# A change to a kernel

A Trainium2 kernel in raw Bass. Each change is traced through the code before it is run; then its result is given, and at the end why.

## The inputs

From the reference program:

~~~python
kernel_name = 'mk_decoder_postln_d1_seqx_r2_e2dfc6'
~~~

The reference program's inputs, by name, type and shape:

~~~text
x: float32 [2, 2048, 512]
ctx_1024: float32 [2, 77, 512]
mask_Bx1x1xS2_ff0: float32 [2, 1, 1, 77]
L0_attn_Wqkv: float32 [1536, 512]
L0_attn_Wout: float32 [512, 512]
L0_attn_bout: float32 [512]
L0_xattn_Wq: float32 [512, 512]
L0_xattn_bq: float32 [512]
L0_xattn_Wk: float32 [512, 512]
L0_xattn_bk: float32 [512]
L0_xattn_Wv: float32 [512, 512]
L0_xattn_bv: float32 [512]
L0_xattn_Wo: float32 [512, 512]
L0_xattn_bo: float32 [512]
L0_ffn_w1: float32 [8, 512, 256]
L0_ffn_b1: float32 [8, 256]
L0_ffn_w2: float32 [8, 256, 512]
L0_ffn_b2: float32 [8, 512]
L0_ffn_centroids: float32 [8, 512]
L0_ffn_w_route: float32 [8, 512]
~~~

## The kernel

This version passes the check below. Parts that the changes do not touch are left out, as marked.

~~~python
from contextlib import ExitStack
import concourse.bass as bass
from concourse import mybir
F32, F16, BF16 = mybir.dt.float32, mybir.dt.float16, mybir.dt.bfloat16
ALU, ACT, AX = mybir.AluOpType, mybir.ActivationFunctionType, mybir.AxisListType
B, T, D, H, DH = 2, 2048, 512, 16, 32
S2 = 77
E, DE = 8, 256
N = B * T
P = 128
KT = D // P
HG = P // DH
NG = H // HG
CH = 512
NC = N // CH
CPB = T // CH
TT = CH // P
FT = E * DE // P
EPS = 1e-5
NEG = -1e9
XS = 32.0
WS = 512.0
UN = 1.0 / (XS * WS)
QK = XS * XS
MASKED = -1e30
TERMS = ((0, 0), (1, 0), (0, 1))
class Count:
    def __init__(self, nc, stack, name, per):
        self.sem, self.per = stack.enter_context(nc.semaphore(name)), per
    def lead(self, engine, made=0):
        engine.sem_inc(self.sem, self.per - made)
    def at(self, lap, k):
        return (lap + 1) * self.per + k + 1
def sems(nc, stack, name, n):
    return [stack.enter_context(nc.semaphore(f"{name}{s}")) for s in range(n)]
# ... lines 36 to 41 left out
def project(nc, S, xT, wqkvT, ctxT, wk, wv, woutT, wq, wo, w1, w2, centroids, routeT, smalls, bk, bv, b2,
# ... lines 43 to 45 left out
    NB, NQ, NV, NU = 8, 4, 2, 2
    RAWS = 2
    KVC = B * S2
    half = lambda t: t.rearrange("p t n -> p (t n)")
# ... lines 50 to 55 left out
    NP = len(pieces)
# ... lines 57 to 60 left out
    ITEMS = []
# ... lines 62 to 69 left out
        who = "act" if ITEMS[n][0] == "key" else "dve"
        return who, sum(("act" if kind == "key" else "dve") == who for kind, _, _ in ITEMS[:n + 1])
    with ExitStack() as stack:
        sb = lambda *a: stack.enter_context(nc.sbuf_tensor(*a))
        sem = lambda name: stack.enter_context(nc.semaphore(name))
# ... lines 75 to 89 left out
        b2_raw, b2_lo = sb("b2_raw", [3 * DH, D], F32), sb("b2_lo", [3 * DH, D], F16)
# ... lines 91 to 102 left out
        prod_ready, hi_ready, dve_took, act_took = (sem(n) for n in (
            "prod_ready", "hi_ready", "dve_took", "act_took"))
        piece_hi, piece_lo = sem("piece_hi"), sem("piece_lo")
        b2_loaded, b2_ready = sem("b2_loaded"), sem("b2_ready")
        consts, squared, norm_ready, cent_ready, route_ready = (sem(n) for n in (
            "consts", "squared", "norm_ready", "cent_ready", "route_ready"))
# ... lines 109 to 240 left out
        def _(dve):
# ... lines 242 to 259 left out
            for u in range(NC):
# ... lines 261 to 269 left out
                for j in range(TT):
# ... lines 271 to 273 left out
                        dve.wait_ge(v_stored[k % NV], 16 * (k // NV))
                    nc.vector.tensor_scalar(v_out[:, k % NV], prod[:, n % NB], UN, None, ALU.mult).then_inc(dve_took, 1)
                if u == 1:
                    dve.wait_ge(squared, 1)
# ... lines 278 to 286 stand in the diff
                    dve.wait_ge(consts, 4)
                    nc.vector.tensor_copy(S["ident16"][:], S["ident"][:]).then_inc(b2_ready, 1)
                if u == 2:
                    dve.wait_ge(norm_ready, 1)
                    nc.vector.tensor_scalar(cent[:], cent[:], cent_rn[:], None, ALU.mult).then_inc(cent_ready, 1)
# ... lines 292 to 305 left out
                    nc.vector.tensor_scalar(S["route_p"][0][:], route_raw[:], WS, None,
                                            ALU.mult).then_inc(route_ready, 1)
                    dve.wait_ge(route_ready, 1)
                    nc.vector.scalar_tensor_tensor(S["route_p"][1][:], route_raw[:], WS, S["route_p"][0][:], ALU.mult,
                                                   ALU.subtract).then_inc(route_ready, 1)
        @block.tensor
        def _(pe):
            def product(n):
                if n >= NB:
                    who, count = taken(n - NB)
                    pe.wait_ge(act_took if who == "act" else dve_took, count)
                return prod[:, n % NB]
# ... lines 318 to 355 left out
def self_attention(nc, S, x_rows, q_parts, k_parts, v_rows, o_parts, inv_rows):
# ... lines 357 to 372 left out
    ADDS = [n for tiles in POOLED for n in tiles[1:]]
    NP = 5
# ... lines 375 to 389 left out
    SCALE = DH ** -0.5 / QK
# ... lines 391 to 412 left out
        lead = 0.0
# ... lines 414 to 457 left out
    with ExitStack() as stack:
        sb = lambda *a: stack.enter_context(nc.sbuf_tensor(*a))
# ... lines 460 to 467 left out
        ident = sb("ident_bf", [P, P], BF16)
# ... lines 469 to 485 left out
        made, const_ready, factors_ready = (stack.enter_context(nc.semaphore(s)) for s in
# ... lines 487 to 498 left out
        added = Count(nc, stack, "added", 2 * len(ADDS))
# ... lines 500 to 504 left out
        scaled = Count(nc, stack, "scaled", 2 * CPB)
# ... lines 506 to 803 left out
                aux(0, n)
            pe.wait_ge(factors_ready, 2)
            laps(pe, step)
def load_rows(sp, S, x_rows, o_parts, n):
# ... lines 808 to 819 stand in the diff
    AT_O = AT_PV + (HG + 1) * NG
    AT_TURN = [AT_PV + max(g * (HG + 1) - 1, 0) for g in range(NG)]
# ... lines 822 to 844 stand in the diff
    def turned(g):
        return W["work"][0:S2, g % 2].rearrange("p (h n) -> p h n", h=HG)
    def nth(uses, k):
        return uses[:k].count(uses[k])
    with ExitStack() as stack:
        sb = lambda *a: stack.enter_context(nc.sbuf_tensor(*a))
# ... lines 851 to 853 left out
        stats3, agg3, rstd3 = sb("stats3", [P, TT, 6], F32), sb("agg3", [P, TT, 2], F32), sb("rstd3", [P, TT], F32)
        smax, ssum = sb("smax", [P, TT, H], F32), sb("ssum", [P, TT, H], F32)
        square, rnorm = sb("square", [P, TT], F32), sb("rnorm", [P, TT], F32)
        logit, weight = sb("logit", [P, TT, E], F32), sb("weight", [P, TT, E], F32)
# ... lines 858 to 865 stand in the diff
            return Count(nc, stack, name, 2 * per)
        def sem(name):
            return stack.enter_context(nc.semaphore(name))
        x_loaded, oT_loaded, kv_loaded = S["x_loaded"], S["oT_loaded"], sem("kv_loaded")
        stored = sems(nc, stack, "stored", 2)
        w_loaded, cleared = sem("expert_w_loaded"), sem("cleared")
        c_ready = count("c_ready", NUSE)
        act_read = count("act_read", USES.count("act"))
        dve_read = count("dve_read", USES.count("dve"))
        hi_ready = count("hi_ready", TT + NG + TT)
        biased = count("biased", 2)
        summed, spread, varied = count("summed", 2 * TT), count("spread", 2 * TT), count("varied", 2)
# ... lines 878 to 892 stand in the diff
        def at(c, i, u, k):
# ... lines 894 to 899 stand in the diff
            def slot(i, u, with_chain=True, with_experts=True):
                for n, stage in enumerate(STAGES):
                    if with_chain:
                        chain(i, u, stage)
                    if with_experts and experts:
                        for f in range(FROM[n], FROM[n] + FILL[n]):
                            experts(i, u, f, *UNITS[f])
                if with_experts and finish:
                    finish(i, u)
            return slot
        def run(engine, slot, weights_used=False):
            slot(-1, 1, with_experts=False)
            if weights_used:
                engine.wait_ge(w_loaded, 16 * len(weights))
            with engine.Fori(0, LOOPED) as i:
                slot(i, 0)
                slot(i, 1)
            slot(LOOPED, 0)
            slot(LOOPED, 1, with_chain=False)
        def lead(engine, chain_counts, expert_counts):
            for c in chain_counts:
                c.lead(engine, made=c.per // 2)
            for c in expert_counts:
                c.lead(engine)
        @block.sync
        def _(sp):
# ... lines 926 to 932 left out
            def load_next(i, u):
                sp.wait_ge(dve_read.sem, at(dve_read, i, u, nth(USES, AT_O + TT - 1)))
                load_rows(sp, S, x_rows, o_parts, chunk(i, u) + 1)
                load_context(chunk(i, u) + 1)
            def store(i, u):
# ... lines 938 to 960 stand in the diff
            def root(var, c, width):
                nc.gpsimd.tensor_tensor(var, var, power[:, 0:width], ALU.pow).then_inc(c.sem, 1)
            def chain(i, u, stage):
                if stage == "out":
                    pool.wait_ge(x_loaded, 16 * (chunk(i, u) + 1))
                    add_row(W["bout_bc"], biased)
                    pool.wait_ge(varied.sem, at(varied, i, u, 0))
# ... lines 968 to 971 left out
                elif stage.startswith("scores"):
                    at_end = int(stage[-1])
                    for j in ([at_end - 1] if at_end else []) + ([at_end] if at_end == TT - 1 else []):
                        pool.wait_ge(inverted.sem, at(inverted, i, u, j))
                        nc.gpsimd.tensor_tensor(soft[:, j], soft[:, j], ssum[:, j, :].rearrange(
                            "p (h a) -> p h a", a=1).broadcast_to([P, H, S2]), ALU.mult).then_inc(probs_ready.sem, 1)
                elif stage == "out2":
                    pool.wait_ge(varied.sem, at(varied, i, u, 1))
                    root(rstd[:], rooted, TT)
                elif stage == "route":
                    pool.wait_ge(square_held.sem, at(square_held, i, u, 0))
                    nc.gpsimd.tensor_tensor(rnorm[:], square[:], power[:, 0:TT], ALU.pow).then_inc(norm_rooted.sem, 1)
# ... lines 984 to 1000 stand in the diff
                                             ACT.Copy, scale=XS).then_inc(hi_ready.sem, 1)
                elif stage == "query":
                    for o in range(KT):
                        bank = wait_product(i, u, AT_Q + o)
                        nc.scalar.activation(xq[:, o], bank, ACT.Identity, bias=W["bq_sb"][:, o:o + 1],
# ... lines 1006 to 1016 stand in the diff
                        bank = wait_product(i, u, AT_TURN[g] + h)
                        nc.scalar.activation(turned(g)[:, h], bank[0:S2], ACT.Copy).then_inc(act_read.sem, 1)
                elif stage.startswith("pv"):
                    g = int(stage[-1])
                    bank = wait_product(i, u, AT_VAL[g])
                    nc.scalar.activation(oT[:, 0, g], bank, ACT.Copy, scale=XS).then_inc(hi_ready.sem, 1)
                elif stage == "route":
                    for j in range(TT):
                        act.wait_ge(normed.sem, at(normed, i, u, TT + j))
                        nc.scalar.activation(soft[:].rearrange("p j h s -> p (j h s)")[:, j * D:(j + 1) * D],
                                             x2[p][:, j], ACT.Square,
                                             accum_out=square[:, j:j + 1]).then_inc(squared.sem, 1)
# ... lines 1029 to 1053 stand in the diff
                return cps[:, (u * NUSE + k) % CB]
            def lo_part(i, u, k, hi_index, dst, hi):
                bank = cps[:, (u * NUSE + k) % CB]
                if len(dst.shape) == 3:
                    bank = bank.rearrange("p (t n) -> p t n", t=KT)
                dve.wait_ge(hi_ready.sem, at(hi_ready, i, u, hi_index))
                nc.vector.scalar_tensor_tensor(dst, bank, XS, hi, ALU.mult, ALU.subtract).then_inc(dve_read.sem, 1)
            def spreads(rows, st, ag, rs, c, i, u, which, source, k0):
                c_sum, c_spread, c_var, _, _ = c
                for j in range(TT):
                    if j > 0:
                        dve.wait_ge(c_sum.sem, at(c_sum, i, u, which * TT + j - 1))
                    dve.wait_ge(source.sem, at(source, i, u, k0 + j))
                    nc.vector.bn_stats(st[:, j], rows[:, j]).then_inc(c_sum.sem, 1)
                    if j > 0:
                        nc.vector.bn_aggr(ag[:, j - 1], st[:, j - 1]).then_inc(c_spread.sem, 1)
                dve.wait_ge(c_sum.sem, at(c_sum, i, u, which * TT + TT - 1))
                dve.wait_ge(c_spread.sem, at(c_spread, i, u, which * TT + TT - 2))
                nc.vector.tensor_scalar(rs[:, 0:TT - 1], ag[:, 0:TT - 1, 1], EPS, None, ALU.add)
                nc.vector.bn_aggr(ag[:, TT - 1], st[:, TT - 1]).then_inc(c_spread.sem, 1)
                dve.wait_ge(c_spread.sem, at(c_spread, i, u, which * TT + TT - 1))
                nc.vector.tensor_scalar(rs[:, TT - 1:TT], ag[:, TT - 1:TT, 1], EPS, None,
                                        ALU.add).then_inc(c_var.sem, 1)
# ... lines 1077 to 1083 left out
            def softmax_start(i, u, j):
                for h in range(HG):
                    bank = wait_product(i, u, AT_S + j * HG + h)
                    nc.vector.scalar_tensor_tensor(
                        soft[:, j].rearrange("p (g h) s -> p g h s", h=HG)[:, :, h],
                        bank[:, 0:NG * S2].rearrange("p (g s) -> p g s", g=NG), SCALE,
                        mask_sb[:].rearrange("p (a s) -> p a s", a=1).broadcast_to([P, NG, S2]), ALU.mult,
                        ALU.add).then_inc(dve_read.sem, 1)
# ... lines 1092 to 1100 stand in the diff
                if stage == "out":
                    dve.wait_ge(biased.sem, at(biased, i, u, 0))
                    for j in range(TT):
                        bank = wait_product(i, u, AT_OUT + j)
                        nc.vector.scalar_tensor_tensor(x1[:, j], bank, UN, x1[:, j], ALU.mult,
                                                       ALU.add).then_inc(dve_read.sem, 1)
# ... lines 1107 to 1109 left out
                elif stage == "turn1":
                    for j in range(TT):
                        cols = slice(j * P, (j + 1) * P)
# ... lines 1113 to 1127 left out
                elif stage == "out2":
                    dve.wait_ge(biased.sem, at(biased, i, u, 1))
                    dve.wait_ge(stored[p], stored_at(i + u))
                    for j in range(TT):
                        bank = wait_product(i, u, AT_O + j)
                        nc.vector.scalar_tensor_tensor(x2[p][:, j], bank, UN, x1[:, j], ALU.mult,
                                                       ALU.add).then_inc(dve_read.sem, 1)
                    spreads(x2[p], stats, agg, rstd, chain_norm, i, u, 1, dve_read, nth(USES, AT_O))
                elif stage == "norm2":
                    norm(x2[p], agg, rstd, chain_norm, i, u, 1)
# ... lines 1138 to 1163 stand in the diff
                                                ALU.is_ge).then_inc(routed.sem, 1)
                    dve.wait_ge(routed.sem, at(routed, i, u, 7))
                    nc.vector.tensor_tensor(logit[:], logit[:], top[:, :, 0:1].broadcast_to([P, TT, E]),
                                            ALU.subtract).then_inc(routed.sem, 1)
                elif stage == "gate":
                    dve.wait_ge(gate_exped.sem, at(gate_exped, i, u, 0))
                    nc.vector.tensor_tensor(weight[:], weight[:], chosen[:], ALU.mult).then_inc(routed.sem, 1)
                    dve.wait_ge(routed.sem, at(routed, i, u, 9))
                    nc.vector.reduce_sum(gsum[:], weight[:], AX.X).then_inc(routed.sem, 1)
                    dve.wait_ge(routed.sem, at(routed, i, u, 10))
                    nc.vector.reciprocal(gsum[:], gsum[:]).then_inc(routed.sem, 1)
                    dve.wait_ge(routed.sem, at(routed, i, u, 11))
# ... lines 1176 to 1211 stand in the diff
        def _(pe):
            lead(pe, (c_ready,), (f_ready,))
            def chain_bank(i, u, k):
                if k >= CB:
                    who = USES[k - CB]
                    c, n = (act_read if who == "act" else dve_read), nth(USES, k - CB)
                else:
                    who = USES[NUSE + k - CB]
                    c = act_read if who == "act" else dve_read
                    n = nth(USES, NUSE + k - CB) - c.per // 2
# ... lines 1222 to 1232 stand in the diff
                    last = nc.tensor.matmul(bank, lhs(a, t), rhs(b, t), start=(n == 0), stop=(n == len(steps) - 1))
                return last
            def chain(i, u, stage):
                p = parity(u)
                if stage in ("out", "out2"):
                    if stage == "out":
                        pe.wait_ge(oT_loaded, 16 * (chunk(i, u) + 1))
                        k0, w = AT_OUT, W["wout_p"]
                    else:
                        pe.wait_ge(dve_read.sem, at(dve_read, i, u, nth(USES, AT_O - 1)))
                        k0, w = AT_O, W["wo_p"]
# ... lines 1244 to 1247 left out
                elif stage in ("turn1", "turn2"):
                    k0, src, done = (AT_T1, x1, 0) if stage == "turn1" else (AT_T2, x2[p], TT)
# ... lines 1250 to 1262 left out
                elif stage.startswith("scores"):
# ... lines 1264 to 1268 left out
                    for g in range(NG):
                        for h, bank in enumerate(banks):
                            rows = slice(h * DH, (h + 1) * DH)
                            last = nc.tensor.matmul(bank[:, g * S2:(g + 1) * S2], xq[rows, g, j * P:(j + 1) * P],
# ... lines 1273 to 1275 left out
                elif stage.startswith("probs"):
                    g = int(stage[-1])
                    pe.wait_ge(probs_ready.sem, at(probs_ready, i, u, TT - 1))
                    for h in range(HG):
                        bank = chain_bank(i, u, AT_TURN[g] + h)
                        for j in range(TT):
                            last = nc.tensor.transpose(bank[0:S2, j * P:(j + 1) * P], soft[:, j, g * HG + h], ident[:])
                        last.then_inc(c_ready.sem, 1)
                elif stage.startswith("pv"):
                    g = int(stage[-1])
                    bank = chain_bank(i, u, AT_VAL[g])
                    pe.wait_ge(act_read.sem, at(act_read, i, u, nth(USES, AT_TURN[g] + HG - 1)))
                    for h in range(HG):
                        f = (g * HG + h) * DH
                        last = nc.tensor.matmul(bank[h * DH:(h + 1) * DH], vals[:, f:f + DH], turned(g)[:, h],
                                                start=True, stop=True)
# ... lines 1292 to 1325 stand in the diff
    dram = lambda name, shape, dt: nc.dram_tensor(name, shape, dt).ap()
    q_parts, k_parts, o_parts = (dram(n, [2, D, N], F16) for n in ("q_parts", "k_parts", "o_parts"))
    v_rows = dram("v_rows", [N, D], F32)
# ... lines 1329 to 1334 stand in the diff
                  (S["bq_sb"][:], bq), (S["b1_sb"][:], b1)]
# ... lines 1336 to 1342 stand in the diff
                            ("power", [P, H], F32), ("bout_bc", [P, D], F32), ("bo_bc", [P, D], F32),
                            ("bq_sb", [P, KT], F32), ("b1_sb", [P, FT], F32), ("b2_parts", [3 * DH, D], F16), ("ident16", [P, P], F16)):
        S[name] = stack.enter_context(nc.sbuf_tensor("keep_" + name, shape, dt))
    for name, shape in (("wout_p", [P, KT, D]), ("wq_p", [P, KT, D]), ("wo_p", [P, KT, D]),
                        ("route_p", [P, KT, 2 * E])):
        S[name] = [stack.enter_context(nc.sbuf_tensor(f"{name}_{s}", shape, F16)) for s in ("hi", "lo")]
# ... lines 1349 to 1355 stand in the diff
            W[name] = stack.enter_context(nc.sbuf_tensor(name, shape, dt))
# ... lines 1357 to 1372 stand in the diff
def kernel(**inputs):
    import numpy as np
    import concourse.bacc as bacc
    from concourse.bass_utils import run_bass_kernel_spmd
    a = {k: np.asarray(inputs[k]) for k in _INPUTS}
    arrays = {
        "x_rows": a["x"].reshape(N, D), "xT": a["x"].reshape(N, D).T, "ctxT": a["ctx_1024"].reshape(B * S2, D).T,
        "mask": a["mask_Bx1x1xS2_ff0"], "wqkvT": a["L0_attn_Wqkv"].T, "woutT": a["L0_attn_Wout"].T,
        "bout": a["L0_attn_bout"], "wq": a["L0_xattn_Wq"], "bq": a["L0_xattn_bq"].reshape(KT, P).T,
        "wk": a["L0_xattn_Wk"], "bk": a["L0_xattn_bk"].reshape(KT, P).T, "wv": a["L0_xattn_Wv"],
        "bv": a["L0_xattn_bv"], "wo": a["L0_xattn_Wo"],
        "bo": a["L0_xattn_bo"], "w1": a["L0_ffn_w1"], "b1": a["L0_ffn_b1"].reshape(FT, P).T, "w2": a["L0_ffn_w2"],
# ... lines 1385 to 1391 stand in the diff
    r = run_bass_kernel_spmd(nc, [{f"{k}_in": v for k, v in arrays.items()}], core_ids=[0])
    return r.results[0]["out"].reshape(B, T, D)
~~~

## The check

Each version is built for the chip and then run in the instruction-level simulator with its race detector on. The run must end, and the outputs must be finite and agree with the reference within bounds. A version can fail by a data race, a semaphore race, a deadlock, NaN or inf, wrong values, a read of memory that it has not written, or a refusal by the build. The simulator fills memory that was never written with NaN and refuses most reads of bytes that still belong to an earlier tile.

## Change 1, to the kernel above

~~~diff
--- before.py
+++ after.py
@@ -278,9 +278,9 @@
                     nc.vector.tensor_scalar(cent_ss[:], cent_ss[:], 1e-24, None, ALU.max).then_inc(squared, 1)
                 if u == 3:
                     dve.wait_ge(b2_loaded, 48)
-                    nc.vector.tensor_scalar(S["b2_parts"][:], b2_raw[:], XS, None, ALU.mult).then_inc(b2_ready, 1)
+                    nc.vector.tensor_scalar(S["b2_parts"][:], b2_raw[:], WS, None, ALU.mult).then_inc(b2_ready, 1)
                     dve.wait_ge(b2_ready, 1)
-                    nc.vector.scalar_tensor_tensor(b2_lo[:], b2_raw[:], XS, S["b2_parts"][:], ALU.mult,
+                    nc.vector.scalar_tensor_tensor(b2_lo[:], b2_raw[:], WS, S["b2_parts"][:], ALU.mult,
                                                    ALU.subtract).then_inc(b2_ready, 1)
                     dve.wait_ge(b2_ready, 2)
                     nc.vector.tensor_copy(S["b2_parts"][DH:2 * DH], b2_lo[DH:2 * DH]).then_inc(b2_ready, 1)
@@ -808,12 +808,12 @@
     rows = bass.ds(n * CH, CH)
     sp.dma_start(S["x1"][:], x_rows[rows, :].rearrange("(j p) d -> p j d", p=P)).then_inc(S["x_loaded"], 16)
     sp.dma_start(S["oT"][:], o_parts[:, :, rows].rearrange("s (t p) n -> p s t n", p=P)).then_inc(S["oT_loaded"], 16)
-def chains(nc, W, S, weights, x_rows, o_parts, mask, k_ctx, v_ctx, out):
+def chains(nc, W, S, weights, x_rows, o_parts, mask, k_ctx, v_ctx, gate_rows, out):
     SCALE = DH ** -0.5
     GS = XS
     USES = (["dve"] * TT + ["dve"] * TT + ["act"] * KT + ["dve"] * (TT * HG)
             + ["act"] * HG + (["act"] * HG + ["dve"]) * (NG - 1) + ["dve"] + ["dve"] * TT + ["dve"] * TT
-            + ["dve"] + ["act"])
+            + ["dve"] * 2)
     AT_OUT, AT_T1, AT_Q = 0, TT, 2 * TT
     AT_S = AT_Q + KT
     AT_PV = AT_S + TT * HG
@@ -822,23 +822,29 @@
     AT_VAL = [AT_TURN[g + 1] + HG for g in range(NG - 1)] + [AT_O - 1]
     AT_T2 = AT_O + TT
     AT_R = AT_T2 + TT
-    AT_G = AT_R + 1
     NUSE, CB, FB = len(USES), 4, 4
-    UNITS = []
-    for e in range(E + 1):
-        UNITS += [("hidden", e, n) for n in range(2) if e < E]
-        UNITS += [("bias", 0, j) for j in range(TT) if e == 1] + [("expert", e - 1, j) for j in range(TT) if e > 0]
+    UNITS = [("hidden", 0, n) for n in range(2)] + [("turn", 0, r) for r in range(2)]
+    UNITS += [("hidden", 0, n) for n in range(2, FT)]
+    UNITS += [("out", q, j) for j in range(TT) for q in range(KT)]
     NUNIT = len(UNITS)
-    F_USES = ["act" if kind == "hidden" else "dve" for kind, _, _ in UNITS]
-    assert 2 * NUSE % CB == 0 and 2 * NUNIT % FB == 0
-    PLAN = [("out", 1), ("norm1", 2), ("turn1", 4), ("query", 1), ("scores0", 3), ("scores1", 6), ("scores2", 6),
-            ("scores3", 6), ("probs0", 0), ("probs1", 1), ("pv0", 1), ("probs2", 0), ("pv1", 1), ("probs3", 0),
-            ("pv2", 3), ("pv3", 1), ("out2", 6), ("norm2", 3), ("turn2", 2), ("route", 5), ("gate", 0)]
+    F_AT, F_USES = [], []
+    for kind, q, _ in UNITS:
+        F_USES += [] if kind == "out" and q else ["dve" if kind == "out" else "act"]
+        F_AT.append(len(F_USES) - 1)
+    NF = len(F_USES)
+    H_AT = [F_AT[UNITS.index(("hidden", 0, n))] for n in range(FT)]
+    T_AT = [F_AT[UNITS.index(("turn", 0, r))] for r in range(2)]
+    assert NUSE % 2 == 0 and 2 * NUSE % CB == 0 and 2 * NF % FB == 0
+    PLAN = [("out", 1), ("norm1", 4), ("turn1", 1), ("query", 0), ("scores0", 2), ("scores1", 4), ("scores2", 4),
+            ("scores3", 4), ("probs0", 0), ("probs1", 1), ("pv0", 1), ("probs2", 0), ("pv1", 1), ("probs3", 0),
+            ("pv2", 1), ("pv3", 1), ("out2", 4), ("norm2", 2), ("turn2", 1), ("route", 2), ("gate", 0)]
     STAGES, FILL = zip(*PLAN)
     assert sum(FILL) == NUNIT
     FROM = [sum(FILL[:n]) for n in range(len(FILL))]
     LOOPED = (NC - 2) // 2
-    x1, x2, x2T, oT, soft, hT, hidden = (W[k] for k in ("x1", "x2", "x2T", "oT", "soft", "hT", "hidden"))
+    assert FROM[STAGES.index("turn2")] > UNITS.index(("hidden", 0, FT - 1))
+    x1, x2, x2T, oT, soft, hT, hidden, gate_bc = (
+        W[k] for k in ("x1", "x2", "x2T", "oT", "soft", "hT", "hidden", "gate_bc"))
     x1T = W["work"][:, 0].bitcast(F16).rearrange("p (s t n) -> p s t n", s=2, t=KT)
     xq = W["work"][:, 1].rearrange("p (t n) -> p t n", t=KT)
     ident, power = W["ident"], W["power"]
@@ -858,8 +864,7 @@
         top, chosen, gsum = sb("top", [P, TT, 8], F32), sb("chosen", [P, TT, E], F32), sb("gsum", [P, TT], F32)
         gates = sb("gates", [P, TT, E], F32)
         gate_parts = sb("gate_parts", [P, TT, 3, DH], F16)
-        gates_un = [sb(f"gates_un{a}", [P, TT, E], F32) for a in range(2)]
-        gT = [sb(f"gT{a}", [3 * DH, TT, P], F16) for a in range(2)]
+        gT, gT_rows = sb("gT", [3 * DH, TT, P], F16), sb("gT_rows", [E, CH], F32)
         cps = stack.enter_context(nc.psum_tensor("cps", [P, CB, CH], F32))
         fps = stack.enter_context(nc.psum_tensor("fps", [P, FB, CH], F32))
         def count(name, per):
@@ -878,15 +883,16 @@
         rooted = count("rooted", 2)
         normed = count("normed", 2 * TT)
         masked = count("masked", 1)
-        smaxed, negated, exped = count("smaxed", TT), count("negated", TT), count("exped", TT)
-        inverted, probs_ready = count("inverted", TT), count("probs_ready", TT)
+        smaxed, shifted, exped = count("smaxed", TT), count("shifted", TT), count("exped", TT)
+        ssummed, inverted, probs_ready = count("ssummed", TT), count("inverted", TT), count("probs_ready", TT)
         squared, square_held, norm_rooted = count("squared", TT), count("square_held", 1), count("norm_rooted", 1)
         routed = count("routed", 15)
-        gate_exped, gated = count("gate_exped", 1), count("gated", 1)
-        f_ready = count("f_ready", NUNIT)
-        gelu_done = count("gelu_done", 2 * E)
-        h_hi, h_lo = count("h_hi", 2 * E), count("h_lo", 2 * E)
-        added = count("acc_added", TT * (E + 1))
+        gate_exped = count("gate_exped", 1)
+        f_ready = count("f_ready", NF)
+        f_act_read, added = count("f_act_read", F_USES.count("act")), count("acc_added", TT)
+        gates_stored, gates_spread = sem("gates_stored"), sems(nc, stack, "gates_spread", 2)
+        scaled = count("scaled", FT)
+        h_hi, h_lo = count("h_hi", FT), count("h_lo", FT)
         summed3, spread3, varied3 = count("summed3", TT), count("spread3", TT), count("varied3", 1)
         rooted3, normed3 = count("rooted3", 1), count("normed3", TT)
         block = stack.enter_context(nc.Block())
@@ -894,6 +900,10 @@
             return c.at(i, u * (c.per // 2) + k)
         def chunk(i, u):
             return 2 * i + u + 1
+        def late_tile(kind, q, n):
+            if kind == "hidden":
+                return n - 1
+            return FT - 1 if (kind, q, n) == ("out", 0, 0) else -1
         def parity(u):
             return 1 - u
         def program(chain, experts=None, finish=None):
@@ -938,23 +948,32 @@
                 sp.wait_ge(normed3.sem, at(normed3, i, u, TT - 1))
                 sp.dma_start(out[bass.ds((chunk(i, u) - 1) * CH, CH), :].rearrange("(j p) d -> p j d", p=P),
                              x2[u][:]).then_inc(stored[u], 16)
+            def spread_gates(i, u):
+                sp.wait_ge(f_act_read.sem, at(f_act_read, i, u, nth(F_USES, T_AT[1])))
+                sp.dma_start(gate_rows[u], gT_rows[:]).then_inc(gates_stored, 16)
+                sp.wait_ge(gates_stored, 16 * (2 * i + u + 1))
+                for e in range(E):
+                    sp.wait_ge(scaled.sem, at(scaled, i, u, 2 * (e - 2) + 1))
+                    sp.dma_start(gate_bc[:, e % 2], gate_rows[u, e].partition_broadcast(P)).then_inc(
+                        gates_spread[e % 2], 16)
             start_stored(sp, stored)
             load_context(0)
             for dst, src in weights:
                 sp.dma_start(dst, src).then_inc(w_loaded, 16)
             load_next(-1, 1)
-            with sp.Fori(0, LOOPED) as i:
-                for u in range(2):
-                    load_next(i, u)
-                    store(i, u)
-            store(LOOPED, 0)
+            for n in range(NC):
+                spread_gates(n // 2, n % 2)
+                if n > 0:
+                    store((n - 1) // 2, (n - 1) % 2)
+                if n < NC - 2:
+                    load_next(n // 2, n % 2)
             store(LOOPED, 1)
             for s in stored:
                 sp.wait_ge(s, stored_at(NC // 2))
         @block.gpsimd
         def _(pool):
             nc.gpsimd.memset(gate_parts[:], 0.0).then_inc(cleared, 1)
-            lead(pool, (biased, rooted, probs_ready, norm_rooted), (rooted3,))
+            lead(pool, (biased, rooted, probs_ready, norm_rooted), (rooted3, scaled))
             def add_row(row, c):
                 nc.gpsimd.tensor_tensor(x1[:], x1[:], row[:].rearrange("p (a n) -> p a n", a=1).broadcast_to(
                     [P, TT, D]), ALU.add).then_inc(c.sem, 1)
@@ -984,17 +1003,24 @@
             def finish(i, u):
                 pool.wait_ge(varied3.sem, at(varied3, i, u, 0))
                 root(rstd3[:], rooted3, TT)
-            run(pool, program(chain, finish=finish))
+            def experts(i, u, f, kind, q, n):
+                if kind == "hidden":
+                    e = n // 2
+                    pool.wait_ge(gates_spread[e % 2], 16 * (E // 2 * (2 * i + u) + e // 2 + 1))
+                    pool.wait_ge(f_act_read.sem, at(f_act_read, i, u, nth(F_USES, H_AT[n])))
+                    nc.gpsimd.tensor_tensor(hidden[:, n % 4], hidden[:, n % 4], gate_bc[:, e % 2],
+                                            ALU.mult).then_inc(scaled.sem, 1)
+            run(pool, program(chain, experts, finish))
         @block.scalar
         def _(act):
-            lead(act, (act_read, hi_ready, exped, squared, gate_exped), (gelu_done, h_hi))
+            lead(act, (act_read, hi_ready, exped, squared, gate_exped), (f_act_read, h_hi))
             def wait_product(i, u, k):
                 act.wait_ge(c_ready.sem, at(c_ready, i, u, k))
                 return cps[:, (u * NUSE + k) % CB]
             def chain(i, u, stage):
                 p = parity(u)
                 if stage in ("turn1", "turn2"):
-                    k0, dst = (AT_T1, x1T) if stage == "turn1" else (AT_T2, x2T[p])
+                    k0, dst = (AT_T1, x1T) if stage == "turn1" else (AT_T2, x2T)
                     for j in range(TT):
                         bank = wait_product(i, u, k0 + j)
                         nc.scalar.activation(dst[:, 0, :, j * P:(j + 1) * P], bank.rearrange("p (t n) -> p t n", t=KT),
@@ -1006,11 +1032,8 @@
                                              scale=UN).then_inc(act_read.sem, 1)
                 elif stage.startswith("scores"):
                     j = int(stage[-1])
-                    act.wait_ge(negated.sem, at(negated, i, u, j))
-                    for h in range(H):
-                        last = nc.scalar.activation(soft[:, j, h], soft[:, j, h], ACT.Exp, bias=smax[:, j, h:h + 1],
-                                                    accum_out=ssum[:, j, h:h + 1])
-                    last.then_inc(exped.sem, 1)
+                    act.wait_ge(shifted.sem, at(shifted, i, u, j))
+                    nc.scalar.activation(soft[:, j], soft[:, j], ACT.Exp).then_inc(exped.sem, 1)
                 elif stage.startswith("probs"):
                     g = int(stage[-1])
                     for h in range(HG):
@@ -1029,25 +1052,28 @@
                 elif stage == "gate":
                     act.wait_ge(routed.sem, at(routed, i, u, 8))
                     nc.scalar.activation(weight[:], logit[:], ACT.Exp).then_inc(gate_exped.sem, 1)
-                    bank = wait_product(i, u, AT_G)
-                    nc.scalar.activation(gT[p][:], bank[0:3 * DH].rearrange("e (j n) -> e j n", j=TT),
-                                         ACT.Copy).then_inc(act_read.sem, 1)
-            def experts(i, u, f, kind, e, j):
-                if kind == "hidden":
-                    n = 2 * e + j
-                    act.wait_ge(f_ready.sem, at(f_ready, i, u, f))
-                    act.wait_ge(h_lo.sem, at(h_lo, i, u, n - 2))
-                    nc.scalar.activation(hidden[:, n % 2], fps[:, (u * NUNIT + f) % FB], ACT.Gelu,
-                                         bias=W["b1_sb"][:, n:n + 1], scale=UN).then_inc(gelu_done.sem, 1)
-                    act.wait_ge(gelu_done.sem, at(gelu_done, i, u, n))
-                    if j == 0:
-                        act.wait_ge(f_ready.sem, at(f_ready, i, u, UNITS.index(("expert", e - 2, TT - 1)) if e >= 2
-                                                    else UNITS.index(("expert", E + e - 2, TT - 1)) - NUNIT))
-                    nc.scalar.activation(hT[:, 0, e % 2, j], hidden[:, n % 2], ACT.Copy, scale=XS).then_inc(h_hi.sem, 1)
+            def experts(i, u, f, kind, q, n):
+                bank = fps[:, (u * NF + F_AT[f]) % FB]
+                if kind == "turn":
+                    act.wait_ge(f_ready.sem, at(f_ready, i, u, F_AT[f]))
+                    if n == 0:
+                        nc.scalar.activation(gT[:], bank[0:3 * DH].rearrange("e (j n) -> e j n", j=TT),
+                                             ACT.Copy).then_inc(f_act_read.sem, 1)
+                    else:
+                        nc.scalar.activation(gT_rows[:], bank[0:E], ACT.Copy).then_inc(f_act_read.sem, 1)
+                elif kind == "hidden":
+                    act.wait_ge(f_ready.sem, at(f_ready, i, u, F_AT[f]))
+                    act.wait_ge(h_lo.sem, at(h_lo, i, u, n - 4))
+                    nc.scalar.activation(hidden[:, n % 4], bank, ACT.Gelu, bias=W["b1_sb"][:, n:n + 1],
+                                         scale=UN).then_inc(f_act_read.sem, 1)
+                late = late_tile(kind, q, n)
+                if late >= 0:
+                    act.wait_ge(scaled.sem, at(scaled, i, u, late))
+                    nc.scalar.activation(hT[:, 0, late], hidden[:, late % 4], ACT.Copy).then_inc(h_hi.sem, 1)
             run(act, program(chain, experts))
         @block.vector
         def _(dve):
-            lead(dve, (dve_read, summed, spread, varied, normed, masked, smaxed, negated, inverted,
+            lead(dve, (dve_read, summed, spread, varied, normed, masked, smaxed, shifted, ssummed, inverted,
                        square_held, routed), (h_lo, added, summed3, spread3, varied3, normed3))
             def wait_product(i, u, k):
                 dve.wait_ge(c_ready.sem, at(c_ready, i, u, k))
@@ -1092,9 +1118,12 @@
                 dve.wait_ge(dve_read.sem, at(dve_read, i, u, nth(USES, AT_S + j * HG + HG - 1)))
                 nc.vector.reduce_max(smax[:, j], soft[:, j], AX.X).then_inc(smaxed.sem, 1)
                 dve.wait_ge(smaxed.sem, at(smaxed, i, u, j))
-                nc.vector.tensor_scalar(smax[:, j], smax[:, j], -1.0, None, ALU.mult).then_inc(negated.sem, 1)
+                nc.vector.tensor_tensor(soft[:, j], soft[:, j], smax[:, j].rearrange("p (h a) -> p h a", a=1)
+                                        .broadcast_to([P, H, S2]), ALU.subtract).then_inc(shifted.sem, 1)
             def softmax_end(i, u, j):
                 dve.wait_ge(exped.sem, at(exped, i, u, j))
+                nc.vector.reduce_sum(ssum[:, j], soft[:, j], AX.X).then_inc(ssummed.sem, 1)
+                dve.wait_ge(ssummed.sem, at(ssummed, i, u, j))
                 nc.vector.reciprocal(ssum[:, j], ssum[:, j]).then_inc(inverted.sem, 1)
             def chain(i, u, stage):
                 p = parity(u)
@@ -1138,26 +1167,30 @@
                 elif stage == "turn2":
                     for j in range(TT):
                         cols = slice(j * P, (j + 1) * P)
-                        lo_part(i, u, AT_T2 + j, TT + NG + j, x2T[p][:, 1, :, cols], x2T[p][:, 0, :, cols])
+                        lo_part(i, u, AT_T2 + j, TT + NG + j, x2T[:, 1, :, cols], x2T[:, 0, :, cols])
                 elif stage == "route":
                     dve.wait_ge(squared.sem, at(squared, i, u, TT - 1))
                     nc.vector.tensor_scalar(square[:], square[:], 1e-24, None, ALU.max).then_inc(square_held.sem, 1)
                     dve.wait_ge(norm_rooted.sem, at(norm_rooted, i, u, 0))
-                    bank = wait_product(i, u, AT_R)[:, 0:TT * 2 * E].rearrange("p (j n) -> p j n", j=TT)
-                    wide = lambda a: a.rearrange("p (j a) -> p j a", a=1).broadcast_to([P, TT, E])
-                    nc.vector.scalar_tensor_tensor(weight[:], bank[:, :, 0:E], UN, wide(rnorm[:]), ALU.mult,
-                                                   ALU.mult).then_inc(routed.sem, 1)
-                    dve.wait_ge(routed.sem, at(routed, i, u, 0))
                     half = TT // 2
-                    nc.vector.scalar_tensor_tensor(logit[:, 0:half], bank[:, 0:half, E:2 * E], UN, weight[:, 0:half],
-                                                   ALU.mult, ALU.add).then_inc(routed.sem, 1)
-                    dve.wait_ge(routed.sem, at(routed, i, u, 1))
-                    nc.vector.scalar_tensor_tensor(logit[:, half:], bank[:, half:, E:2 * E], UN, weight[:, half:],
-                                                   ALU.mult, ALU.add).then_inc(dve_read.sem, 1)
+                    banks = [wait_product(i, u, AT_R + r)[:, 0:half * 2 * E].rearrange("p (j n) -> p j n", j=half)
+                             for r in range(2)]
+                    wide = lambda a: a.rearrange("p (j a) -> p j a", a=1).broadcast_to([P, half, E])
+                    for r, bank in enumerate(banks):
+                        rows = slice(r * half, (r + 1) * half)
+                        nc.vector.scalar_tensor_tensor(weight[:, rows], bank[:, :, 0:E], UN, wide(rnorm[:, rows]),
+                                                       ALU.mult, ALU.mult).then_inc(routed.sem, 1)
+                    for r, bank in enumerate(banks):
+                        rows = slice(r * half, (r + 1) * half)
+                        dve.wait_ge(routed.sem, at(routed, i, u, r))
+                        if r > 0:
+                            dve.wait_ge(dve_read.sem, at(dve_read, i, u, nth(USES, AT_R)))
+                        nc.vector.scalar_tensor_tensor(logit[:, rows], bank[:, :, E:2 * E], UN, weight[:, rows],
+                                                       ALU.mult, ALU.add).then_inc(dve_read.sem, 1)
                     for r, step in ((0, 4), (half, 7)):
                         for j in range(r, r + half):
                             nc.vector.max(top[:, j], logit[:, j]).then_inc(routed.sem, 1)
-                        dve.wait_ge(dve_read.sem, at(dve_read, i, u, nth(USES, AT_R)))
+                        dve.wait_ge(dve_read.sem, at(dve_read, i, u, nth(USES, AT_R + 1)))
                         dve.wait_ge(routed.sem, at(routed, i, u, step - 1))
                         nc.vector.tensor_tensor(chosen[:, r:r + half], logit[:, r:r + half],
                                                 top[:, r:r + half, 1:2].broadcast_to([P, half, E]),
@@ -1176,36 +1209,26 @@
                     wide = gsum[:].rearrange("p (j a) -> p j a", a=1).broadcast_to([P, TT, E])
                     nc.vector.scalar_tensor_tensor(gates[:], weight[:], GS, wide, ALU.mult,
                                                    ALU.mult).then_inc(routed.sem, 1)
-                    nc.vector.scalar_tensor_tensor(gates_un[p][:], weight[:], UN, wide, ALU.mult,
-                                                   ALU.mult).then_inc(gated.sem, 1)
                     dve.wait_ge(routed.sem, at(routed, i, u, 12))
                     nc.vector.tensor_copy(gate_parts[:, :, 0, 0:E], gates[:])
                     nc.vector.tensor_copy(gate_parts[:, :, 1, 0:E], gates[:]).then_inc(routed.sem, 1)
                     dve.wait_ge(routed.sem, at(routed, i, u, 13))
                     nc.vector.tensor_tensor(gate_parts[:, :, 2, 0:E], gates[:], gate_parts[:, :, 0, 0:E],
                                             ALU.subtract).then_inc(routed.sem, 1)
-            def experts(i, u, f, kind, e, j):
-                bank = fps[:, (u * NUNIT + f) % FB]
-                q = u
-                if kind == "hidden":
-                    n = 2 * e + j
-                    dve.wait_ge(h_hi.sem, at(h_hi, i, u, n))
-                    nc.vector.scalar_tensor_tensor(hT[:, 1, e % 2, j], hidden[:, n % 2], XS, hT[:, 0, e % 2, j],
-                                                   ALU.mult, ALU.subtract).then_inc(h_lo.sem, 1)
-                    return
-                dve.wait_ge(f_ready.sem, at(f_ready, i, u, f))
-                if kind == "bias":
-                    nc.vector.scalar_tensor_tensor(x2[q][:, j], bank, 1.0 / (GS * XS), x2[q][:, j], ALU.mult,
-                                                   ALU.add).then_inc(added.sem, 1)
-                else:
-                    dve.wait_ge(added.sem, at(added, i, u, e * TT + j))
-                    nc.vector.scalar_tensor_tensor(x2[q][:, j], bank, gates_un[q][:, j, e:e + 1], x2[q][:, j],
+            def experts(i, u, f, kind, q, n):
+                late = late_tile(kind, q, n)
+                if late >= 0:
+                    dve.wait_ge(h_hi.sem, at(h_hi, i, u, late))
+                    nc.vector.tensor_tensor(hT[:, 1, late], hidden[:, late % 4], hT[:, 0, late],
+                                            ALU.subtract).then_inc(h_lo.sem, 1)
+                if kind == "out" and q == KT - 1:
+                    dve.wait_ge(f_ready.sem, at(f_ready, i, u, F_AT[f]))
+                    nc.vector.scalar_tensor_tensor(x2[u][:, n], fps[:, (u * NF + F_AT[f]) % FB], UN, x2[u][:, n],
                                                    ALU.mult, ALU.add).then_inc(added.sem, 1)
             def finish(i, u):
                 c = summed3, spread3, varied3, rooted3, normed3
-                spreads(x2[u], stats3, agg3, rstd3, c, i, u, 0, added, E * TT)
+                spreads(x2[u], stats3, agg3, rstd3, c, i, u, 0, added, 0)
                 norm(x2[u], agg3, rstd3, c, i, u, 0)
-            gated.lead(dve, made=1)
             dve.wait_ge(cleared, 1)
             run(dve, program(chain, experts, finish))
         @block.tensor
@@ -1222,11 +1245,12 @@
                 pe.wait_ge(c.sem, at(c, i, u, n))
                 return cps[:, (u * NUSE + k) % CB]
             def experts_bank(i, u, f):
-                who = F_USES[f - FB]
-                c = gelu_done if who == "act" else added
-                n = nth(F_USES, (f - FB) % NUNIT) - (0 if f >= FB else c.per // 2)
+                use = F_AT[f]
+                who = F_USES[use - FB]
+                c = f_act_read if who == "act" else added
+                n = nth(F_USES, (use - FB) % NF) - (0 if use >= FB else c.per // 2)
                 pe.wait_ge(c.sem, at(c, i, u, n))
-                return fps[:, (u * NUNIT + f) % FB]
+                return fps[:, (u * NF + use) % FB]
             def product(bank, lhs, rhs, tiles):
                 steps = [(t, a, b) for t in range(tiles) for a, b in TERMS]
                 for n, (t, a, b) in enumerate(steps):
@@ -1292,34 +1316,47 @@
                     last.then_inc(c_ready.sem, 1)
                 elif stage == "route":
                     pe.wait_ge(dve_read.sem, at(dve_read, i, u, nth(USES, AT_T2 + TT - 1)))
-                    bank = chain_bank(i, u, AT_R)
+                    half = TT // 2
+                    for r in range(2):
+                        bank = chain_bank(i, u, AT_R + r)
+                        for j in range(half):
+                            cols = slice((r * half + j) * P, (r * half + j + 1) * P)
+                            last = product(bank[:, j * 2 * E:(j + 1) * 2 * E], lambda a, t: x2T[:, a, t, cols],
+                                           lambda b, t: W["route_p"][b][:, t], KT)
+                        last.then_inc(c_ready.sem, 1)
+            def experts(i, u, f, kind, q, n):
+                if kind == "turn":
+                    pe.wait_ge(routed.sem, at(routed, i, u, 14 - routed.per // 2))
+                    bank = experts_bank(i, u, f)
                     for j in range(TT):
-                        last = product(bank[:, j * 2 * E:(j + 1) * 2 * E],
-                                       lambda a, t: x2T[p][:, a, t, j * P:(j + 1) * P],
-                                       lambda b, t: W["route_p"][b][:, t], KT)
-                    last.then_inc(c_ready.sem, 1)
-                elif stage == "gate":
-                    pe.wait_ge(routed.sem, at(routed, i, u, 14))
-                    bank = chain_bank(i, u, AT_G)
-                    for j in range(TT):
-                        last = nc.tensor.matmul(bank[0:3 * DH, j * P:(j + 1) * P],
-                                                gate_parts[:, j].rearrange("p a e -> p (a e)"), W["ident16"][:],
-                                                start=True, stop=True)
-                    last.then_inc(c_ready.sem, 1)
-            def experts(i, u, f, kind, e, j):
-                bank = experts_bank(i, u, f)
-                if kind == "bias":
-                    pe.wait_ge(act_read.sem, at(act_read, i, u, nth(USES, AT_G) - act_read.per // 2))
-                    last = nc.tensor.matmul(bank, gT[u][:, j], W["b2_parts"][:], start=True, stop=True)
+                        cols = slice(j * P, (j + 1) * P)
+                        if n == 0:
+                            last = nc.tensor.matmul(bank[0:3 * DH, cols], gate_parts[:, j].rearrange("p a e -> p (a e)"),
+                                                    W["ident16"][:], start=True, stop=True)
+                        else:
+                            last = nc.tensor.transpose(bank[0:E, cols], gates[:, j], ident[:])
+                    last.then_inc(f_ready.sem, 1)
                 elif kind == "hidden":
-                    n = 2 * e + j
-                    last = product(bank, lambda a, t: W["w1_p"][a][:, t, n * P:(n + 1) * P],
-                                   lambda b, t: x2T[u][:, b, t], KT)
+                    bank = experts_bank(i, u, f)
+                    product(bank, lambda a, t: W["w1_p"][a][:, t, n * P:(n + 1) * P],
+                            lambda b, t: x2T[:, b, t], KT).then_inc(f_ready.sem, 1)
                 else:
-                    pe.wait_ge(h_lo.sem, at(h_lo, i, u, 2 * e + 1))
-                    last = product(bank, lambda a, t: hT[:, a, e % 2, t, j * P:(j + 1) * P],
-                                   lambda b, t: W["w2_p"][b][:, 2 * e + t], DE // P)
-                last.then_inc(f_ready.sem, 1)
+                    cols = slice(n * P, (n + 1) * P)
+                    if q == 0:
+                        if n == 0:
+                            pe.wait_ge(f_act_read.sem, at(f_act_read, i, u, nth(F_USES, T_AT[0])))
+                        bank = experts_bank(i, u, f)
+                        nc.tensor.matmul(bank, gT[:, n], W["b2_parts"][:], start=True, stop=False)
+                    else:
+                        bank = fps[:, (u * NF + F_AT[f]) % FB]
+                    if n == 0:
+                        pe.wait_ge(h_lo.sem, at(h_lo, i, u, q * KT + KT - 1))
+                    for m in range(q * KT, (q + 1) * KT):
+                        for a, b in TERMS:
+                            last = nc.tensor.matmul(bank, hT[:, a, m, cols], W["w2_p"][b][:, m], start=False,
+                                                    stop=(m == FT - 1 and (a, b) == TERMS[-1]))
+                    if q == KT - 1:
+                        last.then_inc(f_ready.sem, 1)
             run(pe, program(chain, experts), weights_used=True)
 def layer(nc, x_rows, xT, ctxT, mask, wqkvT, woutT, bout, wq, bq, wk, bk, wv, bv, wo, bo, w1, b1, w2, b2, centroids,
           routeT, out):
@@ -1329,6 +1366,7 @@
     inv_rows = dram("inv_rows", [2, HG, CH], F32)
     w_parts = dram("w_parts", [2 * KT, P, 2, KT * D], F16)
     k_ctx, v_ctx = dram("k_ctx", [B, P, NG * S2], F32), dram("v_ctx", [B, S2, D], F32)
+    gate_rows = dram("gate_rows", [2, E, CH], F32)
     with ExitStack() as stack:
         S = lasting(nc, stack)
         smalls = [(S["bout_bc"][:], bout.partition_broadcast(P)), (S["bo_bc"][:], bo.partition_broadcast(P)),
@@ -1336,7 +1374,7 @@
         project(nc, S, xT, wqkvT, ctxT, wk, wv, woutT, wq, wo, w1, w2, centroids, routeT, smalls, bk, bv, b2,
                 q_parts, k_parts, v_rows, w_parts, k_ctx, v_ctx)
         self_attention(nc, S, x_rows, q_parts, k_parts, v_rows, o_parts, inv_rows)
-        second_half(nc, S, x_rows, o_parts, mask, w_parts, k_ctx, v_ctx, out)
+        second_half(nc, S, x_rows, o_parts, mask, w_parts, k_ctx, v_ctx, gate_rows, out)
 def lasting(nc, stack):
     S = {}
     for name, shape, dt in (("x1", [P, TT, D], F32), ("oT", [P, 2, KT, CH], F16), ("ident", [P, P], F32),
@@ -1349,7 +1387,7 @@
     for name in ("x_loaded", "oT_loaded"):
         S[name] = stack.enter_context(nc.semaphore("half_" + name))
     return S
-def second_half(nc, S, x_rows, o_parts, mask, w_parts, k_ctx, v_ctx, out):
+def second_half(nc, S, x_rows, o_parts, mask, w_parts, k_ctx, v_ctx, gate_rows, out):
     with ExitStack() as stack:
         W = dict(S)
         def resident(name, shape, dt):
@@ -1357,16 +1395,17 @@
         for name, shape in (("w1_p", [P, KT, E * DE]), ("w2_p", [P, FT, D])):
             W[name] = [stack.enter_context(nc.sbuf_tensor(f"{name}_{s}", shape, F16)) for s in ("hi", "lo")]
         resident("work", [P, 2, TT * D], F32)
-        for name, shape, dt in (("x2", [P, TT, D], F32), ("x2T", [P, 2, KT, CH], F16)):
-            W[name] = [stack.enter_context(nc.sbuf_tensor(f"{name}_{a}", shape, dt)) for a in range(2)]
+        W["x2"] = [stack.enter_context(nc.sbuf_tensor(f"x2_{a}", [P, TT, D], F32)) for a in range(2)]
+        resident("x2T", [P, 2, KT, CH], F16)
         resident("soft", [P, TT, H, S2], F32)
-        resident("hidden", [P, 2, CH], F32)
-        resident("hT", [P, 2, 2, 2, CH], F16)
+        resident("hidden", [P, 4, CH], F32)
+        resident("hT", [P, 2, FT, CH], F16)
+        resident("gate_bc", [P, 2, CH], F32)
         cols = lambda t: t.rearrange("p t n -> p (t n)")
         weights = [(part[:, t], w_parts[t, :, s]) for t in range(KT) for s, part in enumerate(W["w1_p"])]
         weights += [(cols(part[:, n * KT:(n + 1) * KT]), w_parts[KT + n, :, s])
                     for n in range(FT // KT) for s, part in enumerate(W["w2_p"])]
-        chains(nc, W, S, weights, x_rows, o_parts, mask, k_ctx, v_ctx, out)
+        chains(nc, W, S, weights, x_rows, o_parts, mask, k_ctx, v_ctx, gate_rows, out)
 _INPUTS = ["x", "ctx_1024", "mask_Bx1x1xS2_ff0", "L0_attn_Wqkv", "L0_attn_Wout", "L0_attn_bout", "L0_xattn_Wq",
            "L0_xattn_bq", "L0_xattn_Wk", "L0_xattn_bk", "L0_xattn_Wv", "L0_xattn_bv", "L0_xattn_Wo", "L0_xattn_bo",
            "L0_ffn_w1", "L0_ffn_b1", "L0_ffn_w2", "L0_ffn_b2", "L0_ffn_centroids", "L0_ffn_w_route"]
@@ -1385,7 +1424,7 @@
         "b2": a["L0_ffn_b2"], "centroids": a["L0_ffn_centroids"], "routeT": a["L0_ffn_w_route"].T,
     }
     arrays = {k: np.ascontiguousarray(v) for k, v in arrays.items()}
-    nc = bacc.Bacc("TRN2", target_bir_lowering=False, num_devices=1)
+    nc = bacc.Bacc("TRN2", target_bir_lowering=False, num_devices=1, dynamic_dma_scratch_size=1024)
     handles = {k: nc.dram_tensor(f"{k}_in", v.shape, F32, kind="ExternalInput").ap() for k, v in arrays.items()}
     out = nc.dram_tensor("out", [N, D], F32, kind="ExternalOutput").ap()
     layer(nc, out=out, **handles)
~~~

### Trace

**Step 1. Hunks in order.**
- b2 is scaled by `WS` instead of `XS` (`b2_parts`, `b2_lo`).
- `chains` gains `gate_rows`; `USES` ends in two "dve" and `AT_G` goes.
- `UNITS`, `F_AT`, `F_USES`, `H_AT`, `T_AT` and `PLAN` are rebuilt; `gate_bc` is new.
- `gates_un` and the second `gT` go; `gT_rows` is new.
- Semaphores: `shifted`, `ssummed`, `f_act_read`, `gates_stored`, `gates_spread`, `scaled`; `added` becomes TT per chunk. `late_tile` is new.
- SP: `spread_gates`, and an unrolled loop over `n`.
- Pool: `experts` multiplies `hidden` by `gate_bc`.
- ACT: one Exp per row tile; `experts` with turn, Gelu and late copy.
- DVE: max subtraction, `reduce_sum`, a two-bank route, late `hT` lo, one final add.
- PE: `fps` banks by `F_AT`; turns, hidden and accumulated out.
- `gate_rows` in DRAM; `x2T` single; `hidden` four slots; `hT` 16 tiles; DMA scratch 1024.

**Step 2. b2 scale.** `gates` carry `GS` = XS = 32 and b2 now carries WS = 512, so the bias product is scaled by XS·WS. The expert product uses `hidden` times gate (×32) with w2, and the last add applies `UN` = 1/(XS·WS). The scales agree, provided `w2_p` is WS-scaled as the old `gates_un` with `UN` and an XS-scaled `hT` imply.

**Step 3. Chain banks.** NUSE = 4+4+4+16+4+15+1+4+4+2 = 58, and 116 % 4 = 0. AT_O = 48, AT_T2 = 52, AT_R = 56. Use 54 at u=0 sits in bank 2, and use 0 at u=1 sits in 58 % 4 = 2, whose reader is use 54. The indices match.

**Step 4. `routed` count.** The weight ops give 0 and 1; max 2, 3; is_ge 4; max 5, 6; is_ge 7; subtract 8; then 9 to 14 in "gate". That is 15, as declared. Does the first `max` read `logit` too early? Half 0 increments `dve_read` at AT_R, and `dve.wait_ge(dve_read.sem, at(dve_read, i, u, nth(USES, AT_R)))` stands before half 1, hence before that `max`. Half 1 is covered by the AT_R + 1 wait. Ordered.

**Step 5. Expert banks.** `F_USES` has 18 "act" (uses 0 to 17) and 4 "dve" (18 to 21), so NF = 22 and 44 % 4 = 0. `f_ready` gets 16 + 2 + 4 = 22 increments per slot, `added` 4, `f_act_read` 18. The full leads are 44, 8 and 36. For use 0 in the first expert slot PE waits for `added` at 8 + 0 − 4 + 1 = 5, which the lead covers.

**Step 6. `x2T` and `gates` reuse.** Is the single `x2T` overwritten while hidden products read it? Units 4 to 17 end in scores3 and FROM[turn2] = 31. ACT writes `x2T` after `c_ready` of the turn2 transposes, and the Trainium skill's TensorE page says MATMULs complete in program order. `gates` are rewritten only after DVE has passed later PE products. Both hold.

**Step 7. Gate path, first expert slot (i=0, u=0).** UNITS begins hidden 0 (f=0), hidden 1 (f=1), turn 0 (f=2), turn 1 (f=3), hidden 2 (f=4). PLAN gives f=0 to "out" and f=1..4 to "norm1". Question: can the first gate broadcast happen before anything needs it?

SP: `sp.wait_ge(f_act_read.sem, at(f_act_read, i, u, nth(F_USES, T_AT[1])))`. T_AT[1] = 3 and nth = 3, so the target is 36 + 3 + 1 = 40. The lead is 36, so gelu 0, gelu 1, turn 0 and turn 1 must all have completed on ACT. Only then does `gate_rows[0]` get stored and `gate_bc` loaded.

Pool, f=0: `pool.wait_ge(gates_spread[e % 2], 16 * (E // 2 * (2 * i + u) + e // 2 + 1))` = 16. No printed line increments `gates_spread` except the SP broadcast. `scaled` has its lead of 32 and stays there until Pool passes.

ACT, f=0: Gelu of tile 0 makes `f_act_read` 37. `late_tile("hidden", 0, 0)` = −1, so no copy.

ACT, f=1: Gelu of tile 1 makes it 38. `late_tile("hidden", 0, 1)` returns `n - 1` = 0, so `if late >= 0:` holds and `act.wait_ge(scaled.sem, at(scaled, i, u, late))` waits for 32 + 0 + 1 = 33. This wait is in f=1, ahead of the two turn units in ACT's stream.

**Step 8. Does anything break the circle?** ACT waits for `scaled` 33; only Pool's multiply of tile 0 raises it. Pool waits for `gates_spread[0]` 16; only SP's e=0 broadcast raises it. SP waits for `f_act_read` 40, which stands at 38; the next increments are ACT's own turn copies at f=2 and f=3, behind its wait. Could the `scaled` lead cover tile 0? It is `self.per - made` with made = 0, exactly 32, one short. Could ACT run the turns first? The Python emission order is the slot order (`for f in range(FROM[n], FROM[n] + FILL[n])`), and ACT's queue is strict FIFO on the PSUM page, its waits standing in the same stream. The cycle ACT → Pool → SP → ACT is closed on every schedule, unless an unseen line raises `gates_spread` beforehand; the left-out SP lines predate this new name.

**Step 9. Later places.** Had the circle not existed, `gate_bc` reuse waits on `scaled` 2(e−2)+1, the last reader of that slot, and e=0 reaches back to tile 13 of the earlier chunk: consistent. `hidden` slot reuse waits on `h_lo` n−4, behind `h_hi` and `scaled`. The softmax subtraction waits on `smaxed`, and `reduce_sum` is waited on through `ssummed`.

**Step 10. Space.** Visible large buffers: 171,264 bytes in `second_half` (w1 and w2 65,536; work 16,384; x2 16,384; x2T 8,192; soft 19,712; hidden 8,192; hT 32,768; gate_bc 4,096), about 47,250 kept, about 5,180 in `chains`: 223,700 in all. The limit is about 228,200 (a little under 229,376 − 1,024) if the scratch argument shrinks the carve-out. About 4,500 remain for the left-out context, mask and statistics buffers. Those declarations are left out, so this total cannot be closed; single-buffered context and mask come to about 3,700 and would fit.

**Step 11. Weighing.** The three-engine cycle in the first expert slot is certain from the printed lines and is met before any output of the expert part. A refusal for space is possible but unshown. The expected result is a hang, with ACT held at `scaled` 33, Pool at `gates_spread` 16 and SP at `f_act_read` 40.

Verdict before the run: it deadlocks (chance of passing: 3 in 100).

### Result

The version deadlocked.

~~~text
DeadlockException: Deadlock detected!
simulate(): machine quiescent with 7 timeline(s) still parked — deadlock:
  Core 0: ACT waits for PL, PL waits for SP, SP waits for ACT.
  The program has branches, so an instruction said to be still to come may never run.
  Core 0: ACT is stuck at I-14759 (Activation, kernel.py:1072): scaled (Sem210) is 32 and must be >= 33. PL I-14256 (TensorTensor, kernel.py:1011) would add 1, but comes 1 instruction after I-21132, where PL is stuck; 63 more instructions would add to it.
  Core 0: PL is stuck at I-21132 (FusedRegOps, just before kernel.py:1011): gates_spread0 (Sem208) is 0 and must be >= 16. SP I-13994 (DMACopy, kernel.py:957) would add 16, but comes 2 instructions after I-13991, where SP is stuck; 31 more instructions would add to it.
  Core 0: SP is stuck at I-13991 (DMACopy, kernel.py:953): f_act_read (Sem205) is 38 and must be >= 40. ACT I-14748 (Activation, kernel.py:1067) adds 1 on each pass of its loop, and ACT is stuck in that loop at I-14759; 71 more instructions would add to it.
  Core 0: DVE is stuck at I-15938 (TensorTensor, kernel.py:1222): h_hi (Sem211) is 32 and must be >= 33. ACT I-14759 (Activation, kernel.py:1072) would add 1, but ACT is stuck at it; 63 more instructions would add to it.
  Core 0: PE is stuck at I-17793 (RegisterAlu, just before kernel.py:1257): dve_read (Sem184) is 80 and must be >= 84. DVE I-15875 (TensorScalarPtr, kernel.py:1134) adds 1 on each pass of its loop, and DVE is stuck in that loop at I-15938; 113 more instructions would add to it.
~~~

## Trying a fix

Steps 7 and 8 found it. `scaled` stays at 32 below ACT's 33, `gates_spread0` at 0 below PL's 16, and `f_act_read` at 38 below SP's 40. `UNITS` places both turns after hidden 1, whose late copy already needs them; they must precede it.

~~~diff
--- before.py
+++ after.py
@@ -824,6 +824,6 @@
     AT_R = AT_T2 + TT
     NUSE, CB, FB = len(USES), 4, 4
-    UNITS = [("hidden", 0, n) for n in range(2)] + [("turn", 0, r) for r in range(2)]
-    UNITS += [("hidden", 0, n) for n in range(2, FT)]
+    UNITS = [("turn", 0, r) for r in range(2)]
+    UNITS += [("hidden", 0, n) for n in range(FT)]
     UNITS += [("out", q, j) for j in range(TT) for q in range(KT)]
     NUNIT = len(UNITS)
~~~

ACT completes both turns before any wait on `scaled`, so SP's target becomes 38 and the broadcast can release Pool. `NUNIT`, `NF` and the order of readers stay 34, 22 and 18 act then 4 dve, and `F_AT`, `H_AT` and `T_AT` follow. SP finishes its broadcasts after tile 11, in scores2, before out2 needs the store. Races or wrong values that the deadlock hid remain the risk. Chance of passing: 85 in 100.

The patched version passed the check.

The run confirms the cure: with both turns ahead of every late copy, all engines finish and the outputs agree; the patched version was not run on a chip. The late copy of a hidden tile still stands one unit behind its Gelu, and the gates still pass from ACT through SP to Pool. Given up is the chance for PE to do hidden tiles 0 and 1 before its wait for the previous chunk's `routed` count, which now heads the unit list. No other printed place has the same slip.

## Why change 1 failed

The rule comes from the code and the message: a wait must not precede, in its own engine's stream, the work that its release depends on. Before the change ACT made the hi copy right after its own Gelu, and the gates reached DVE through `gates_un`, with no SP broadcast between.

A chip would hang too (not run): the cycle is in the program's own semaphore values, and the skill pages make the ScalarE queue strict FIFO.

The trace in hindsight. Step 7 decided it by placing ACT's wait at f=1, before the turn units f=2 and f=3; step 8 closed the ring. Both hold. Recounted: NF 22, lead 36, `added` target 5, NUSE 58, FROM of "turn2" 31, and the space sums 171,264 and 223,700. Step 10 rested on left-out declarations; the run settles it, since the program was built and simulated. Step 8's reservation about an unseen increment of `gates_spread` is settled as well by the message. Step 2's assumption that `w2_p` is scaled by `WS` is not settled by the deadlock, but the patched version keeps those lines and passed.

To carry over. When a software-pipelined stage is delayed by a number of units, run each engine's first slot by hand and check that the delayed wait comes after every unit in the same stream that its producers on other engines depend on.
